# A change to a kernel

A Trainium2 kernel in Tile for eight cores. Each change is traced through the code before it is run; then its result is given, and at the end why.

## The inputs

From the reference program:

~~~python
kernel_name = 'mk_xattn_seq_d2_seqx_r4_65af5c'
~~~

The reference program's inputs, by name, type and shape, before any split over the cores:

~~~text
x: bfloat16 [4, 1024, 256]
ctx_1024: bfloat16 [4, 154, 256]
L0_xattn_Wq1: bfloat16 [256, 256]
L0_xattn_Wkv1: bfloat16 [256, 512]
L0_xattn_Wo1: bfloat16 [256, 256]
L0_xattn_bo1: bfloat16 [256]
L0_xattn_Wq2: bfloat16 [256, 256]
L0_xattn_Wkv2: bfloat16 [256, 512]
L0_xattn_Wo2: bfloat16 [256, 256]
L0_xattn_bo2: bfloat16 [256]
L0_xattn_Wff1: bfloat16 [256, 2048]
L0_xattn_bff1: bfloat16 [2048]
L0_xattn_Wff2: bfloat16 [1024, 256]
L0_xattn_bff2: bfloat16 [256]
L0_xattn_ln1_s: bfloat16 [256]
L0_xattn_ln1_b: bfloat16 [256]
L0_xattn_ln2_s: bfloat16 [256]
L0_xattn_ln2_b: bfloat16 [256]
L0_xattn_ln3_s: bfloat16 [256]
L0_xattn_ln3_b: bfloat16 [256]
L1_xattn_Wq: bfloat16 [256, 256]
L1_xattn_bq: bfloat16 [256]
L1_xattn_Wk: bfloat16 [256, 256]
L1_xattn_bk: bfloat16 [256]
L1_xattn_Wv: bfloat16 [256, 256]
L1_xattn_bv: bfloat16 [256]
~~~

## The kernel

This version passes the check below.

~~~python
from collections import deque
from concourse import mybir, bass
F32 = mybir.dt.float32
BF = mybir.dt.bfloat16
I32 = mybir.dt.int32
U32 = mybir.dt.uint32
AF = mybir.ActivationFunctionType
ALU = mybir.AluOpType
AX = mybir.AxisListType
ET = mybir.EngineType
EPS = 1e-5
NK = 154
LIMIT = 60.0
def input_shard_spec():
    return {
        "x": (("core_a", "core_b"), None, None),
        "ctx_1024": (("core_a", "core_b"), None, None),
    }
class Item:
    def __init__(self, scores, act, after, pe=0.26, cost=0.905, after_pe=None, after_dve=0.0, needs=None, keys=()):
        self.keys = keys
        self.needs = needs
        self.scores, self.act, self.after = scores, act, after
        self.pe, self.cost, self.after_pe, self.after_dve = pe, cost, after_pe, after_dve
        self.stream = None
class Flow:
    SEM, SWITCH = 0.1, 0.11
    def __init__(self):
        self.pe = self.act = self.dve = 0.0
        self.streams, self.extra = [], deque()
        self.slots = deque([0.0, 0.0], maxlen=2)
        self.banks = deque([0.0, 0.0], maxlen=2)
        self.mode = None
        self.made, self.fresh, self.at = set(), [], {}
        self.pool = 0.0
        self.immediate = self.last = False
    def add(self, gen, rank=1, delay=0.0):
        s = [gen, self.pe + delay, rank]
        self.streams.append(s)
        return s
    def use_pe(self, dt, after, mode):
        start = max(self.pe, after) + (self.SWITCH if mode != self.mode else 0.0)
        self.mode = mode
        self.pe = start + dt
        return self.pe + self.SEM
    def step(self, s):
        try:
            y = next(s[0])
        except StopIteration:
            self.streams.remove(s)
            return
        if isinstance(y, list):
            self.extra.extend(y)
            y[-1].stream = s
            s[1] = float("inf")
            return
        pe, act, dve, lat = y
        t = s[1]
        if pe:
            t = self.use_pe(pe, max(t, self.banks[0]), "m")
        if act:
            self.act = max(self.act, t) + act
            t = self.act + self.SEM
        if dve:
            self.dve = max(self.dve, t) + dve
            t = self.dve + self.SEM
        if pe:
            self.banks.append(t)
        for key in self.fresh:
            self.at[key] = t
        self.fresh.clear()
        s[1] = t + lat if lat or s[2] else self.pe
    def make(self, key):
        self.made.add(key)
        self.fresh.append(key)
    def use_pool(self, dt, after):
        self.pool = max(self.pool, after) + dt
        return self.pool - after + self.SEM
    def need(self, stream, *what):
        while not self.made.issuperset(what):
            self.step(stream)
    def issue(self, it):
        it.scores()
        t = self.use_pe(it.pe, self.slots[0], "s")
        it.act()
        self.act = max(self.act, t) + it.cost
        end = self.act + self.SEM
        if it.after_pe is None:
            it.after()
            if it.after_dve:
                self.dve = max(self.dve, end) + it.after_dve
                end = self.dve + self.SEM
            self.slots.append(end)
        else:
            self.slots.append(end)
            self.pending.append((end, it))
        if it.stream is not None:
            it.stream[1] = end
    def run(self, items=()):
        items, self.pending = deque(items), deque()
        while items or self.extra or self.pending or self.streams:
            if not items and not self.pending and not self.last:
                self.last = True
                self.tail()
            now = self.pe + 0.02
            choice = []
            if items or self.extra:
                q = self.extra if self.extra else items
                known = self.made.issuperset(q[0].keys)
                t = max([self.slots[0]] + [self.at.get(k, 0.0) for k in q[0].keys])
                if known or not self.streams:
                    choice.append((t, 0, lambda: self.issue(q.popleft())))
            if self.pending:
                end, it = self.pending[0]
                if it.needs in self.made or not self.streams or len(self.pending) > 5:
                    choice.append((max(end, self.at.get(it.needs, 0.0)), 1, self.finish))
            for s in self.streams:
                if s[1] < float("inf"):
                    choice.append((s[1], 2 + s[2], lambda s=s: self.step(s)))
            ready = [c for c in choice if c[0] <= now]
            if ready:
                min(ready, key=lambda c: (c[1], c[0]))[2]()
                continue
            t = min(c[0] for c in choice)
            self.pe = max(self.pe, t)
    def finish(self):
        end, it = self.pending.popleft()
        if it.after():
            t = self.use_pe(it.after_pe, end, "v")
            if it.after_dve:
                self.dve = max(self.dve, t) + it.after_dve
    def request(self, *its):
        if self.immediate:
            for it in its:
                it.scores()
                it.act()
                it.after()
        else:
            yield list(its)
def kernel(tc, ins, outs):
    nc = tc.nc
    pid = nc.sync.partition_id()
    half = pid % 2
    W = lambda n: ins["L0_xattn_" + n]
    L = lambda n: ins["L1_xattn_" + n]
    flow = Flow()
    lead = []
    with (
        tc.sbuf_pool(name="const", bufs=1) as cp,
        tc.sbuf_pool(name="work", bufs=1) as wk,
        tc.sbuf_pool(name="pbuf", bufs=10) as pp,
        tc.psum_pool(name="spool", bufs=2) as sp,
        tc.psum_pool(name="upool", bufs=2) as up,
        tc.psum_pool(name="mpool", bufs=2) as mp,
    ):
        mm = nc.tensor.matmul
        tp = nc.tensor.transpose
        wide = [False]
        turn = [0]
        def ps(dt=F32):
            n = 512 if dt == F32 else 1024
            if wide[0]:
                turn[0] += 1
                if turn[0] % 2:
                    return up.tile([128, n], dt, name="mu", tag="u")
            return mp.tile([128, n], dt, name="m", tag="m")
        xv = ins["x"][0]
        x_all = cp.tile([128, 8, 256], BF, name="x_all")
        own = xv[bass.ds(half * 512, 512), :].rearrange("(p t) f -> p t f", p=128)
        oth = xv[bass.ds((1 - half) * 512, 512), :].rearrange("(p t) f -> p t f", p=128)
        for i in range(2):
            nc.sync.dma_start(out=x_all[:, 2 * i : 2 * i + 2, :], in_=own[:, 2 * i : 2 * i + 2, :])
        nc.sync.dma_start(out=x_all[:, 4:8, :], in_=oth)
        def colvec(name, ap, eng):
            t = cp.tile([128, 2], BF, name=name)
            eng.dma_start(out=t[:], in_=ap.rearrange("(k p) -> p k", p=128))
            return t
        def wload(name, ap, kt, n, eng):
            t = cp.tile([128, kt, n], BF, name=name)
            eng.dma_start(out=t[:], in_=ap.rearrange("(k p) n -> p k n", p=128))
            return t
        def bcast(name, ap):
            t = cp.tile([128, 256], BF, name=name)
            nc.sync.dma_start(out=t[:], in_=ap.rearrange("(o n) -> o n", o=1).broadcast_to([128, 256]))
            return t
        wkv1 = wload("wkv1", W("Wkv1"), 2, 512, nc.scalar)
        wq1 = wload("wq1", W("Wq1"), 2, 256, nc.scalar)
        s1 = colvec("s1", W("ln1_s"), nc.scalar)
        b1 = colvec("b1", W("ln1_b"), nc.scalar)
        ctx = cp.tile([128, 2, 256], BF, name="ctx")
        nc.sync.dma_start(out=ctx[:, 0, :], in_=ins["ctx_1024"][0][0:128, :])
        nc.vector.memset(ctx[:, 1, :].bitcast(U32), 0)
        nc.sync.dma_start(out=ctx[0:26, 1, :], in_=ins["ctx_1024"][0][128:154, :])
        wkv2 = wload("wkv2", W("Wkv2"), 2, 512, nc.sync)
        wq2 = wload("wq2", W("Wq2"), 2, 256, nc.sync)
        wkL = wload("wkL", L("Wk"), 2, 256, nc.sync)
        wqL = cp.tile([128, 2, 257], BF, name="wqL")
        nc.sync.dma_start(out=wqL[:, :, 0:256], in_=L("Wq").rearrange("(k p) n -> p k n", p=128))
        nc.sync.dma_start(out=wqL[:, :, 256], in_=L("bq").rearrange("(k p) -> p k", p=128))
        wvL = wload("wvL", L("Wv"), 2, 256, nc.sync)
        bv = bcast("bv", L("bv"))
        bo1 = bcast("bo1", W("bo1"))
        ident = cp.tile([128, 128], BF, name="ident")
        ones = cp.tile([128, 256], BF, name="ones")
        epsc = cp.tile([128, 1], F32, name="epsc")
        mhalf = cp.tile([128, 2], F32, name="mhalf")
        va = [cp.tile([128, 2, 16, 32], BF, name=f"va{i}") for i in range(4)]
        wk1p = cp.tile([128, 2, 16, 32], BF, name="wk1p")
        wq1p = cp.tile([128, 2, 16, 32], BF, name="wq1p")
        wk2p = cp.tile([128, 2, 16, 32], BF, name="wk2p")
        wq2p = cp.tile([128, 2, 16, 32], BF, name="wq2p")
        wo1 = cp.tile([128, 4, 256], BF, name="wo1")
        wo2 = cp.tile([128, 4, 256], BF, name="wo2")
        bff1 = cp.tile([128, 2048], BF, name="bff1")
        def pad(dst, w, eng):
            eng.tensor_copy(dst[:, :, :, 0:16], w.rearrange("p k (h i) -> p k h i", i=16))
        zT = [cp.tile([128, 2, 256], BF, name=f"zT{i}") for i in range(4)]
        z1 = {}
        mv1 = cp.tile([128, 8, 2], F32, name="mv1")
        kq0 = [cp.tile([128, 2, 256], BF, name=f"kq0{g}") for g in range(4)]
        kTt = [[cp.tile([128, 2, 256], BF, name=f"kT{i}{gg}") for gg in range(2)] for i in range(1, 4)]
        q1t = [cp.tile([128, 2, 256], BF, name=f"q1{gg}") for gg in range(2)]
        qp = [cp.tile([128, 2, 4, 256], BF, name=f"qp{c}") for c in range(2)]
        def pad_q(c, gs):
            for j in range(4):
                r = slice(32 * j, 32 * j + 32)
                if c == 0:
                    for g in gs:
                        nc.vector.tensor_copy(qp[c][r, j % 2, g, :], kq0[g][r, 1, :])
                else:
                    nc.vector.tensor_copy(qp[c][r, j % 2, gs[0] : gs[-1] + 1, :], q1t[gs[0] // 2][r, :, :])
        def kT(i, g):
            return kq0[g][:, 0, :] if i == 0 else kTt[i - 1][g // 2][:, g % 2, :]
        def qT(c, g):
            return kq0[g][:, 1, :] if c == 0 else q1t[g // 2][:, g % 2, :]
        def ln1_stats(i):
            for t in range(2 * i, 2 * i + 2):
                st = wk.tile([128, 6], F32, name="st", tag="st", bufs=4)
                nc.vector.bn_stats(st[:], x_all[:, t, :])
                nc.vector.bn_aggr(mv1[:, t, :], st[:])
        def rstd_pow(var, n, tag):
            rs = wk.tile([128, n], F32, name="rs" + tag, tag="rs" + tag, bufs=2)
            ve = wk.tile([128, n], F32, name="ve" + tag, tag="ve" + tag, bufs=2)
            nc.vector.tensor_scalar(ve[:], var, EPS, None, op0=ALU.add)
            nc.gpsimd.tensor_tensor(rs[:], ve[:], mhalf[:, 0:n], op=ALU.pow)
            return rs
        def ln1_apply(i, eng, rs):
            z1[i] = wk.tile([128, 2, 256], BF, name="z1", tag="z1", bufs=2)
            for j in range(2):
                t = 2 * i + j
                eng.tensor_scalar(z1[i][:, j, :], x_all[:, t, :], mv1[:, t, 0:1], rs[:, j : j + 1], op0=ALU.subtract, op1=ALU.mult)
        def ln1_transpose(i, act=False):
            pt = ps(BF)[:, 0:512].rearrange("p (k n) -> p k n", k=2)
            for j in range(2):
                for k in range(2):
                    tp(pt[:, k, j * 128 : (j + 1) * 128], z1[i][:, j, k * 128 : (k + 1) * 128], ident[:])
            for k in range(2):
                if act and k:
                    nc.scalar.activation(zT[i][:, k, :], pt[:, k, :], AF.Identity, scale=s1f[:, k : k + 1], bias=b1f[:, k : k + 1])
                else:
                    nc.vector.tensor_scalar(zT[i][:, k, :], pt[:, k, :], s1[:, k : k + 1], b1[:, k : k + 1], op0=ALU.mult, op1=ALU.add)
        def proj(dst, parts):
            pk = ps().rearrange("p (a n) -> p a n", a=2)
            for a, (w, g, i) in enumerate(parts):
                for k in range(2):
                    mm(pk[:, a, :], lhsT=w[:, k, 4 * g : 4 * g + 4, :], rhs=zT[i][:, k, :], start=k == 0, stop=k == 1)
            return pk
        def proj_kq0(g):
            pk = proj(None, [(wk1p, g, 0), (wq1p, g, 0)])
            nc.scalar.copy(kq0[g][:, 0, :], pk[:, 0, :])
            nc.vector.tensor_copy(kq0[g][:, 1, :], pk[:, 1, :])
            flow.act += 0.26
            pad_q(0, [g])
            flow.make(("k", 0, g // 2, g))
        def proj_k(i, gg):
            pk = proj(None, [(wk1p, 2 * gg, i), (wk1p, 2 * gg + 1, i)])
            nc.vector.tensor_copy(kTt[i - 1][gg][:], pk)
            flow.make(("k", i, gg))
        def proj_q1(gg):
            pk = proj(None, [(wq1p, 2 * gg, 1), (wq1p, 2 * gg + 1, 1)])
            nc.vector.tensor_copy(q1t[gg][:], pk)
            pad_q(1, [2 * gg, 2 * gg + 1])
            flow.make(("q1", gg))
        def proj_v(i):
            pv = ps().rearrange("p (j n) -> p j n", j=2)
            for j in range(2):
                for k in range(2):
                    mm(pv[:, j, :], lhsT=zT[i][:, k, j * 128 : (j + 1) * 128], rhs=wkv1[:, k, 256:512], start=k == 0, stop=k == 1)
            nc.vector.tensor_copy(va[i][:, :, :, 0:16], pv.rearrange("p j (h d) -> p j h d", d=16))
            flow.make(("v", i))
        todo = []
        def attn1_items(n, kp_major, ub, done, shift=None):
            c, qs = n // 2, slice(n % 2 * 128, n % 2 * 128 + 128)
            order = [(g, kp) for kp in range(4) for g in range(4)] if kp_major else [(g, kp) for g in range(4) for kp in range(4)]
            utile, left = {}, {g: 4 for g in range(4)}
            span = 4 if kp_major else 2
            def values(g, kp, pt):
                flow.need(lead[0], ("v", kp))
                b, a = divmod(g, span)
                if b not in utile:
                    utile[b] = up.tile([128, 512], F32, name="u", tag="u")
                u = utile[b][:, 128 * a : 128 * a + 128]
                for kk in range(2):
                    for j in range(4):
                        mm(
                            u[32 * j : 32 * j + 32, :],
                            lhsT=va[kp][:, kk, 4 * g + j, :],
                            rhs=pt[:, j // 2, j % 2, kk, :],
                            start=left[g] == 4 and kk == 0 and a == 0,
                            stop=left[g] == 1 and kk == 1,
                            skip_group_check=True,
                        )
                left[g] -= 1
                if g % span == span - 1 and left[g] == 0:
                    gs = list(range(g + 1 - span, g + 1))
                    nc.vector.tensor_copy(ub[:, gs[0] : g + 1, :], utile[b][:, 0 : 128 * span].rearrange("p (a n) -> p a n", a=span))
                    done(gs)
            def make(g, kp):
                box = {}
                keys = [("k", 0, g // 2, g) if kp == 0 else ("k", kp, g // 2)]
                if c == 1:
                    keys.append(("q1", g // 2))
                def scores():
                    flow.need(lead[0], *keys)
                    st = sp.tile([128, 2, 2, 2, 128], F32, name="s", tag="s")
                    box["s"] = st
                    for kk in range(2):
                        for j in (0, 2, 1, 3):
                            r = slice(64 * (j // 2), 64 * (j // 2) + 64)
                            o = st[:, j // 2, j % 2, kk, :]
                            mm(o, lhsT=kT(kp, g)[r, kk * 128 : (kk + 1) * 128], rhs=qp[c][r, j % 2, g, qs], start=True, stop=shift is None)
                            if shift is not None:
                                mm(o, lhsT=shift[0][:, 4 * g + j, :], rhs=shift[1][:], start=False, stop=True)
                def act():
                    p = pp.tile([128, 2, 2, 2, 128], BF, name="p", tag="p")
                    nc.scalar.activation(p[:], box["s"][:], AF.Exp, scale=0.125)
                    box["p"] = p
                def after():
                    todo.append(lambda: values(g, kp, box["p"]))
                    if len(todo) < 4:
                        return False
                    for v in todo:
                        v()
                    todo.clear()
                    return True
                return Item(scores, act, after, after_pe=0.53, after_dve=0.35 if kp == 3 and g % span == span - 1 else 0.0, needs=("v", kp), keys=keys)
            return [make(g, kp) for g, kp in order]
        cT = cp.tile([128, 2, 160], BF, name="cT")
        cTr = cp.tile([128, 2, 4, 32], BF, name="cTr")
        k2T = cp.tile([128, 4, 160], BF, name="k2T")
        k2r = cp.tile([128, 16, 32], BF, name="k2r")
        k2a = cp.tile([128, 2, 4, 128], BF, name="k2a")
        v2a = cp.tile([128, 16, 32], BF, name="v2a")
        v2r = cp.tile([128, 4, 128], BF, name="v2r")
        tailmask = cp.tile([128, 32], BF, name="tailmask")
        mrow = cp.tile([128, 4, 32], BF, name="mrow")
        m1T = cp.tile([128, 2, 257], BF, name="m1T")
        aL = cp.tile([128, 2, 160], BF, name="aL")
        c0 = cp.tile([128, 160], BF, name="c0")
        vL = cp.tile([128, 2, 256], BF, name="vL")
        wvLT = cp.tile([128, 2, 256], BF, name="wvLT")
        xb1 = cp.tile([128, 4, 256], F32, name="xb1")
        spread = cp.tile([16, 512], BF, name="spread")
        selh = cp.tile([128, 32], BF, name="selh")
        p3s = [cp.tile([128, 160], BF, name=f"p3{t}") for t in range(4)]
        box = {}
        def idle(n):
            d = ps()
            for _ in range(n):
                mm(d[:, 0:256], lhsT=ones[:, 0:128], rhs=ones[:], start=True, stop=True)
        def tail():
            wide[0] = True
            for s in flow.streams:
                s[2] = 2.3 - s[2] if 1 <= s[2] < 1.5 else 1.15
            flow.banks = deque([0.0] * 4, maxlen=4)
        flow.idle, flow.tail = idle, tail
        def pool_fills():
            g = nc.gpsimd
            g.memset(wk2p[:, :, :, 16:32], 0.0)
            pad(wk2p, wkv2[:, :, 0:256], g)
            g.memset(qp[1][:].bitcast(U32), 0)
            g.memset(k2r[:].bitcast(U32), 0)
            g.memset(k2a[:].bitcast(U32), 0)
            g.memset(v2a[:, :, 16:32], 1.0)
            g.memset(v2r[:], 0.0)
            g.memset(mrow[:], 0.0)
            g.memset(mrow[0:1, :, 0:26], 1.0)
            g.memset(c0[:], 0.0)
        def pool_late():
            g = nc.gpsimd
            for t in range(4):
                g.tensor_tensor(xb1[:, t, :], x_all[:, t, :], bo1[:], op=ALU.add)
            g.memset(spread[:], 1.0)
            g.affine_select(out=spread[:], in_=spread[:], pattern=[[1, 512]], compare_op=ALU.is_ge, fill=0.0, base=0, channel_multiplier=-32)
            g.affine_select(out=spread[:], in_=spread[:], pattern=[[-1, 512]], compare_op=ALU.is_ge, fill=0.0, base=31, channel_multiplier=32)
            g.memset(wq2p[:, :, :, 16:32], 0.0)
            pad(wq2p, wq2[:], g)
            g.memset(selh[:], 1.0)
            g.affine_select(out=selh[:], in_=selh[:], pattern=[[-32, 32]], compare_op=ALU.is_ge, fill=0.0, base=0, channel_multiplier=1)
            g.affine_select(out=selh[:], in_=selh[:], pattern=[[32, 32]], compare_op=ALU.is_ge, fill=0.0, base=31, channel_multiplier=-1)
            for v in ("s2", "b2", "s3", "b3"):
                f = cp.tile([128, 2], F32, name=v + "f")
                g.tensor_copy(f[:], box[v][:])
                box[v] = f
            for t in range(4):
                g.memset(p3s[t][:, NK:160], 0.0)
        def late_loads():
            for t, ap in ((wo1, W("Wo1")), (wo2, W("Wo2"))):
                nc.gpsimd.memset(t[:].bitcast(U32), 0)
                v = ap.rearrange("(g j i) n -> j i g n", j=4, i=16)
                for j in range(4):
                    nc.sync.dma_start(out=t[32 * j : 32 * j + 16, :, :], in_=v[j])
                if t is wo1:
                    box["s2"], box["b2"] = colvec("s2", W("ln2_s"), nc.sync), colvec("b2", W("ln2_b"), nc.sync)
            box["s3"], box["b3"] = colvec("s3", W("ln3_s"), nc.sync), colvec("b3", W("ln3_b"), nc.sync)
            box["bo2"] = bcast("bo2", W("bo2"))
            box["bff2"] = bcast("bff2", W("bff2"))
            box["wff1"] = wload("wff1", W("Wff1"), 2, 2048, nc.sync)
            box["wff2"] = wload("wff2", W("Wff2"), 8, 256, nc.sync)
            nc.gpsimd.memset(bff1[:].bitcast(U32), 0)
            nc.sync.dma_start(out=bff1[0:1, :], in_=W("bff1").rearrange("(o n) -> o n", o=1))
        def ctx_side():
            pt = ps(BF)[:, 0:320].rearrange("p (k n) -> p k n", k=2)
            for k in range(2):
                tp(pt[:, k, 0:128], ctx[:, 0, k * 128 : (k + 1) * 128], ident[:])
                tp(pt[:, k, 128:160], ctx[0:32, 1, k * 128 : (k + 1) * 128], ident[0:32, 0:32])
            nc.vector.tensor_copy(cT[:], pt)
            for j in range(4):
                nc.vector.tensor_copy(cTr[:, :, j, :], cT[:, :, 128:160])
            yield 0.3, 0, 0.4, 0
            for gg in range(2):
                pk = ps()[:, 0:320].rearrange("p (a n) -> p a n", a=2)
                for a in range(2):
                    g = 2 * gg + a
                    for k in range(2):
                        mm(pk[:, a, :], lhsT=wk2p[:, k, 4 * g : 4 * g + 4, :], rhs=cT[:, k, :], start=k == 0, stop=k == 1)
                nc.vector.tensor_copy(k2T[:, 2 * gg : 2 * gg + 2, :], pk)
                yield 0.33, 0, 0.4, 0
            for j in range(4):
                r = slice(32 * j, 32 * j + 32)
                nc.gpsimd.tensor_copy(k2r[r, j:16:4, :], k2T[r, :, 128:160])
                nc.gpsimd.tensor_copy(k2a[r, j % 2, :, :], k2T[r, :, 0:128])
            pv = ps()[:, 0:256]
            for k in range(2):
                mm(pv, lhsT=cT[:, k, 0:128], rhs=wkv2[:, k, 256:512], start=k == 0, stop=k == 1)
            nc.vector.tensor_copy(v2a[:, :, 0:16], pv.rearrange("p (h d) -> p h d", d=16))
            yield 0.27, 0, 0.33, 0.6
            pv = ps()
            for k in range(2):
                mm(pv[:, 0:256], lhsT=cTr[:, k, :, :], rhs=wkv2[:, k, 256:512], start=k == 0, stop=k == 1)
            mm(pv[:, 256:288], lhsT=mrow[:], rhs=ones[:, 0:32], start=True, stop=True)
            nc.vector.tensor_copy(tailmask[:], pv[:, 256:288])
            v = pv[:, 0:256].rearrange("p (g h d) -> p g h d", g=4, d=16)
            for j in range(4):
                r = slice(32 * j, 32 * j + 32)
                nc.vector.tensor_copy(v2r[r, :, 32 * j : 32 * j + 16], v[r, :, j, :])
                for g in range(4):
                    nc.gpsimd.tensor_copy(v2r[r, g, 32 * j + 16 : 32 * j + 32], tailmask[r, 0:16])
            yield 0.4, 0, 0.65, 1.0
            flow.made.add("ctx2")
            for f in range(2):
                pm = ps()
                for g in range(2):
                    mm(pm[:, 0:257], lhsT=wkL[:, g, f * 128 : (f + 1) * 128], rhs=wqL[:, g, :], start=g == 0, stop=g == 1)
                nc.vector.tensor_copy(m1T[:, f, :], pm[:, 0:257])
                yield 0.27, 0, 0.33, 0
            pt = ps(BF)[:, 0:512].rearrange("p (k n) -> p k n", k=2)
            for k in range(2):
                for g in range(2):
                    tp(pt[:, k, g * 128 : (g + 1) * 128], wvL[:, g, k * 128 : (k + 1) * 128], ident[:])
            nc.vector.tensor_copy(wvLT[:], pt)
            yield 0.3, 0, 0.33, 0
            pa = ps()
            for f in range(2):
                for k in range(2):
                    mm(pa[:, 160 * f : 160 * f + 160], lhsT=m1T[:, k, f * 128 : (f + 1) * 128], rhs=cT[:, k, :], start=k == 0, stop=k == 1)
            for k in range(2):
                mm(pa[0:1, 320:480], lhsT=m1T[:, k, 256:257], rhs=cT[:, k, :], start=k == 0, stop=k == 1)
            nc.vector.tensor_copy(aL[:], pa[:, 0:320].rearrange("p (f n) -> p f n", f=2))
            nc.vector.tensor_copy(c0[0:1, :], pa[0:1, 320:480])
            yield 0.5, 0, 0.65, 0
            pv = ps().rearrange("p (i n) -> p i n", i=2)
            for i, n in ((0, 128), (1, 32)):
                for k in range(2):
                    mm(pv[0:n, i, :], lhsT=cT[:, k, i * 128 : i * 128 + n], rhs=wvLT[:, k, :], start=k == 0, stop=k == 1)
            for i, n in ((0, 128), (1, 32)):
                nc.vector.tensor_tensor(vL[0:n, i, :], pv[0:n, i, :], bv[0:n, :], op=ALU.add)
            yield 0.55, 0, 0.7, 0
            flow.made.add("ctx")
        mxk = cp.tile([128, 4], F32, name="mxk")
        mxq = cp.tile([128, 2], F32, name="mxq")
        mx2 = cp.tile([128, 8], F32, name="mx2")
        def norm_max(dst, srcs, n):
            sqs = []
            for ap in srcs:
                m = ap.shape[1]
                sq = wk.tile([128, m, n], BF, name="sq", tag=f"sq{m}_{n}", bufs=5 - m if m < 4 else 2)
                sqs += [sq[:, a, :] for a in range(m)]
                for a in range(0, m, 2):
                    r = slice(a, min(m, a + 2))
                    if flow.last and flow.act < flow.dve:
                        nc.scalar.square(sq[:, r, :], ap[:, r, :])
                        yield 0, 0.05 + 0.0009 * n * (r.stop - a), 0, 0
                    else:
                        nc.vector.tensor_tensor(sq[:, r, :], ap[:, r, :], ap[:, r, :], op=ALU.mult)
                        yield 0, 0, 0.0008 * n * (r.stop - a), 0
            if not flow.last:
                yield 0, 0, 0, 1.0
            pm = ps()[:, 0:n]
            for g in range(4):
                mm(pm[32 * g : 32 * g + 32, :], lhsT=selh[:], rhs=sqs[g], start=True, stop=True)
            nc.vector.tensor_reduce(dst, pm, axis=AX.X, op=ALU.max)
            yield 0.25, 0, 0.3, 0
        def until(what):
            while what not in flow.made:
                yield 0, 0, 0, 0.5
        def guard1():
            yield from until("ctx2")
            for i in range(4):
                srcs = [kq0[g][:, 0:1, :] for g in range(4)] if i == 0 else [kTt[i - 1][gg][:] for gg in range(2)]
                yield from norm_max(mxk[:, i : i + 1], srcs, 256)
            yield from norm_max(mxq[:, 0:1], [kq0[g][:, 1:2, :] for g in range(4)], 256)
            yield from norm_max(mxq[:, 1:2], [q1t[gg][:] for gg in range(2)], 256)
            yield from norm_max(mx2[:, 0:1], [k2T[:]], 160)
        flag = cp.tile([1, 2], I32, name="flag")
        bounds = [0]
        def counted(gen):
            yield from gen
            bounds[0] += 1
            if bounds[0] == 5:
                yield from verdict()
        def verdict():
            t = wk.tile([128, 8], F32, name="vd", tag="vd")
            nc.vector.tensor_reduce(t[:, 0:1], mxk[:], axis=AX.X, op=ALU.max)
            nc.vector.tensor_reduce(t[:, 1:2], mxq[:], axis=AX.X, op=ALU.max)
            nc.vector.tensor_reduce(t[:, 2:3], mx2[:, 1:5], axis=AX.X, op=ALU.max)
            nc.vector.tensor_tensor(t[:, 3:4], t[:, 0:1], t[:, 1:2], op=ALU.mult)
            nc.vector.tensor_tensor(t[:, 4:5], mx2[:, 0:1], t[:, 2:3], op=ALU.mult)
            ok = wk.tile([128, 2], BF, name="vok", tag="vok")
            nc.vector.tensor_scalar(ok[:], t[:, 3:5], (8.0 * LIMIT) ** 2, None, op0=ALU.is_le)
            pm = ps()
            mm(pm[0:1, 0:2], lhsT=ones[:, 0:1], rhs=ok[:], start=True, stop=True)
            nok = wk.tile([1, 2], F32, name="nok", tag="nok")
            nc.vector.tensor_copy(nok[:], pm[0:1, 0:2])
            nc.vector.tensor_scalar(flag[:, 0:1], nok[:, 0:1], nok[:, 1:2], None, op0=ALU.add)
            yield 0.1, 0, 0.2, 0
        def evac(dst, src, dt, scale=None, bias=None):
            if flow.last and flow.act + dt < flow.dve + dt:
                if scale is None:
                    nc.scalar.copy(dst, src)
                else:
                    nc.scalar.activation(dst, src, AF.Identity, scale=scale, bias=bias)
                return dt, 0
            if scale is None:
                nc.vector.tensor_copy(dst, src)
            else:
                nc.vector.tensor_scalar(dst, src, scale, bias, op0=ALU.mult, op1=ALU.add)
            return 0, dt
        o_all = cp.tile([128, 4, 256], BF, name="o_all")
        every = cp.tile([128, 8, 4, 256], BF, name="every")
        def normalize(us, aT, n):
            G, T = us.shape[1], n // 128
            sm = ps()
            for t in range(T):
                for g in range(G):
                    c = 4 * (t * G + g)
                    mm(sm[:, c : c + 4], lhsT=us[:, g, t * 128 : (t + 1) * 128], rhs=ident[:, 16:128:32], start=True, stop=True)
            rc = wk.tile([128, T, 4 * G], BF, name="rc", tag=f"rc{G}{T}", bufs=3)
            with nc.allow_low_precision(reason="softmax normalizer in bf16"):
                nc.vector.reciprocal(rc[:], sm[:, 0 : 4 * T * G].rearrange("p (t h) -> p t h", t=T))
            yield 0.08, 0, 0.17, 0
            pr = ps(BF)
            for t in range(T):
                tp(pr[0 : 4 * G, t * 128 : (t + 1) * 128], rc[:, t, :], ident[:])
            rT = wk.tile([4 * G, n], BF, name="rT", tag=f"rT{G}{n}", bufs=3)
            a, d = evac(rT[:], pr[0 : 4 * G, 0:n], 0.2)
            yield 0.1, a, d, 0
            rb = ps()
            for g in range(G):
                mm(rb[:, g * n : (g + 1) * n], lhsT=spread[0 : 4 * G, g * 128 : (g + 1) * 128], rhs=rT[:], start=True, stop=True)
            nc.vector.tensor_tensor(aT, us, rb[:, 0 : G * n].rearrange("p (g n) -> p g n", g=G), op=ALU.mult)
            yield 0.07 * G, 0, 0.15 * G, 0
        def layer_norm_T(xr, s, b, zzT, sfx):
            mv = wk.tile([128, 2], F32, name="mv", tag="mv" + sfx, bufs=2)
            st = wk.tile([128, 6], F32, name="st", tag="st", bufs=4)
            nc.vector.bn_stats(st[:], xr[:])
            nc.vector.bn_aggr(mv[:], st[:])
            rs = rstd_pow(mv[:, 1:2], 1, "l" + sfx)
            yield 0.53, 0, 0.85, max(0.7, flow.use_pool(0.55, max(flow.pe, flow.dve) + 0.85))
            zz = wk.tile([128, 256], BF, name="zz", tag="zz" + sfx, bufs=2)
            nc.vector.tensor_scalar(zz[:], xr[:], mv[:, 0:1], rs[:], op0=ALU.subtract, op1=ALU.mult)
            yield 0, 0, 0.33, 0
            pt = ps(BF)
            for k in range(2):
                tp(pt[:, k * 128 : (k + 1) * 128], zz[:, k * 128 : (k + 1) * 128], ident[:])
            ad = [evac(zzT[:, k, :], pt[:, k * 128 : (k + 1) * 128], 0.26, s[:, k : k + 1], b[:, k : k + 1]) for k in range(2)]
            yield 0.15, ad[0][0] + ad[1][0], ad[0][1] + ad[1][1], 0
        def out_proj(aT, wo, res, xr):
            po = ps()[:, 0:256]
            for g in range(4):
                mm(po, lhsT=aT[:, g, :], rhs=wo[:, g, :], start=g == 0, stop=g == 3)
            nc.vector.tensor_tensor(xr[:], po, res, op=ALU.add)
        def post(n, aT, sel=None):
            c, t = n // 2, n % 2
            sfx = str(n)
            x1 = wk.tile([128, 256], F32, name="x1", tag="x1" + sfx)
            out_proj(aT[:], wo1, xb1[:, 2 * c + t, :], x1)
            zzT = wk.tile([128, 2, 128], BF, name="zzT", tag="zzT" + sfx, bufs=2)
            yield from layer_norm_T(x1, box["s2"], box["b2"], zzT, sfx)
            nc.gpsimd.tensor_tensor(x1[:], x1[:], box["bo2"][:], op=ALU.add)
            flow.use_pool(0.63, flow.dve)
            q2 = wk.tile([128, 4, 128], BF, name="q2", tag="q2" + sfx)
            pq = ps().rearrange("p (g n) -> p g n", g=4)
            for g in range(4):
                for k in range(2):
                    mm(pq[:, g, :], lhsT=wq2p[:, k, 4 * g : 4 * g + 4, :], rhs=zzT[:, k, :], start=k == 0, stop=k == 1)
            a, d = evac(q2[:], pq, 0.55)
            yield 0.53, a, d, 0
            mT = None
            yield from until("ctx2")
            if sel is None:
                flow.add(counted(norm_max(mx2[:, 1 + n : 2 + n], [q2[:]], 128)), rank=1.15 if flow.last else 3)
            else:
                m2 = wk.tile([128, 16], BF, name="m2", tag="m2")
                for h in range(16):
                    r = slice(32 * (h % 4), 32 * (h % 4) + 32)
                    sx = ps()[:, 0:NK]
                    mm(sx, lhsT=q2[r, h // 4, :], rhs=k2T[r, h // 4, 0:NK], start=True, stop=True)
                    nc.vector.tensor_reduce(m2[:, h : h + 1], sx, axis=AX.X, op=ALU.max, negate=True)
                pt = ps(BF)[0:16, 0:128]
                tp(pt, m2[:], ident[:])
                mT = wk.tile([16, 128], BF, name="mT2", tag="mT2")
                nc.vector.tensor_copy(mT[:], pt)
            last = mT is None
            pr = wk.tile([128, 4, 128], BF, name="pr", tag="pr" + sfx)
            sr = ps().rearrange("p (g n) -> p g n", g=4)
            for g in range(4):
                mm(sr[:, g, :], lhsT=k2r[:, 4 * g : 4 * g + 4, :], rhs=q2[:, g, :], start=True, stop=last)
                if not last:
                    mm(sr[:, g, :], lhsT=spread[:, g * 128 : (g + 1) * 128], rhs=mT[:], start=False, stop=True)
            nc.scalar.activation(pr[:], sr, AF.Exp, scale=0.125)
            yield 0.27, 0.48, 0, 0
            p2 = []
            def make(gg):
                bx = {}
                def scores():
                    s = sp.tile([128, 2, 4, 128], F32, name="s", tag="s")
                    bx["s"] = s
                    for a in range(2):
                        g = 2 * gg + a
                        for j in (0, 2, 1, 3):
                            r = slice(64 * (j // 2), 64 * (j // 2) + 64)
                            mm(s[:, j // 2, 2 * a + j % 2, :], lhsT=k2a[r, j % 2, g, :], rhs=q2[r, g, :], start=True, stop=last)
                            if not last:
                                mm(s[:, j // 2, 2 * a + j % 2, :], lhsT=sel[:, 4 * g + j, :], rhs=mT[:], start=False, stop=True)
                def act():
                    p = pp.tile([128, 2, 4, 128], BF, name="p", tag="p")
                    nc.scalar.activation(p[:], bx["s"][:], AF.Exp, scale=0.125)
                    p2.append(p)
                return Item(scores, act, lambda: None)
            yield from flow.request(make(0), make(1))
            us = wk.tile([128, 4, 128], BF, name="us2", tag="us2" + sfx)
            u = ps().rearrange("p (g n) -> p g n", g=4)
            for g in range(4):
                mm(u[:, g, :], lhsT=v2r[:, g, :], rhs=pr[:, g, :], start=g == 0, stop=True, skip_group_check=True)
            for g in range(4):
                for j in range(4):
                    mm(u[32 * j : 32 * j + 32, g, :], lhsT=v2a[:, 4 * g + j, :], rhs=p2[g // 2][:, j // 2, 2 * (g % 2) + j % 2, :], start=False, stop=True, skip_group_check=True)
            a, d = evac(us[:], u, 0.55)
            yield 0.55, a, d, 0
            yield from normalize(us[:], us[:], 128)
            x2 = wk.tile([128, 256], F32, name="x2", tag="x2" + sfx)
            out_proj(us[:], wo2, x1[:], x2)
            zzT = wk.tile([128, 2, 128], BF, name="zzT", tag="zzT" + sfx, bufs=2)
            yield from layer_norm_T(x2, box["s3"], box["b3"], zzT, sfx)
            nc.gpsimd.tensor_tensor(x2[:], x2[:], box["bff2"][:], op=ALU.add)
            flow.use_pool(0.63, flow.dve)
            hT = wk.tile([128, 8, 128], BF, name="hT", tag="hT" + sfx)
            def make_ff(fp):
                bx = {}
                def scores():
                    pf = sp.tile([128, 2, 4, 128], F32, name="s", tag="s")
                    bx["s"] = pf
                    for w, off in ((0, 1024), (1, 0)):
                        for i in range(2):
                            col = off + (2 * fp + i) * 128
                            mm(pf[:, w, i, :], lhsT=bff1[:, col : col + 128], rhs=ones[:, 0:128], start=True, stop=False)
                            for k in range(2):
                                mm(pf[:, w, i, :], lhsT=box["wff1"][:, k, col : col + 128], rhs=zzT[:, k, :], start=False, stop=k == 1)
                def act():
                    th = wk.tile([128, 2, 128], BF, name="th", tag="th" + sfx, bufs=2)
                    nc.scalar.activation(th[:], bx["s"][:, 0, 0:2, :], AF.Tanh, scale=0.851)
                    bx["th"] = th
                def after():
                    a = wk.tile([128, 2, 128], BF, name="ga", tag="ga" + sfx, bufs=2)
                    nc.vector.scalar_tensor_tensor(a[:], bx["th"][:], 1.0, bx["s"][:, 0, 0:2, :], op0=ALU.add, op1=ALU.mult)
                    nc.vector.tensor_tensor(hT[:, 2 * fp : 2 * fp + 2, :], a[:], bx["s"][:, 1, 0:2, :], op=ALU.mult)
                return Item(scores, act, after, pe=0.8, cost=0.265, after_dve=0.68)
            if flow.last:
                yield from flow.request(*(make_ff(fp) for fp in range(4)))
            else:
                for fp in range(4):
                    yield from flow.request(make_ff(fp))
            x3b = wk.tile([128, 256], BF, name="x3b", tag="x3b" + sfx)
            pf = ps()[:, 0:256]
            for f in range(8):
                mm(pf, lhsT=hT[:, f, :], rhs=box["wff2"][:, f, :], start=f == 0, stop=f == 7)
            nc.vector.scalar_tensor_tensor(x3b[:], pf, 0.5, x2[:], op0=ALU.mult, op1=ALU.add)
            yield 1.05, 0, 0.34, 0
            pt = ps(BF)[:, 0:256]
            for k in range(2):
                tp(pt[:, k * 128 : (k + 1) * 128], x3b[:, k * 128 : (k + 1) * 128], ident[:])
            x3T = wk.tile([128, 256], BF, name="x3T", tag="x3T" + sfx)
            a, d = evac(x3T[:], pt, 0.3)
            yield 0.15, a, d, 0
            yield from until("ctx")
            s = ps()[:, 0:NK]
            mm(s, lhsT=ones[:, 0:128], rhs=c0[:, 0:NK], start=True, stop=False)
            for k in range(2):
                mm(s, lhsT=x3T[:, k * 128 : (k + 1) * 128], rhs=aL[:, k, 0:NK], start=False, stop=k == 1)
            nm = wk.tile([128, 1], F32, name="nm", tag="nm" + sfx)
            nc.vector.tensor_reduce(nm[:], s, axis=AX.X, op=ALU.max, negate=True)
            p3 = p3s[n]
            sm = wk.tile([128, 1], F32, name="sm", tag="sm" + sfx)
            nc.scalar.activation(p3[:, 0:NK], s, AF.Exp, bias=nm[:], accum_out=sm[:])
            ri = wk.tile([128, 1], F32, name="ri", tag="ri" + sfx)
            nc.vector.reciprocal(ri[:], sm[:])
            yield 0.25, 0.4, 0.35, 0.2
            pt2 = ps(BF)
            tp(pt2[:, 0:128], p3[:, 0:128], ident[:])
            tp(pt2[0:32, 128:256], p3[:, 128:160], ident[:])
            p3T = wk.tile([128, 256], BF, name="p3T", tag="p3T" + sfx)
            evac(p3T[:, 0:128], pt2[:, 0:128], 0.15)
            a, d = evac(p3T[0:32, 128:256], pt2[0:32, 128:256], 0.15)
            yield 0.15, 2 * a, 2 * d, 0
            pf2 = ps()[:, 0:256]
            mm(pf2, lhsT=p3T[:, 0:128], rhs=vL[:, 0, :], start=True, stop=False)
            mm(pf2, lhsT=p3T[0:32, 128:256], rhs=vL[0:32, 1, :], start=False, stop=True)
            nc.vector.scalar_tensor_tensor(o_all[:, 2 * c + t, :], pf2, ri[:], x3b[:], op0=ALU.mult, op1=ALU.add)
            yield 0.27, 0, 0.34, 0
        ub = [cp.tile([128, 4, 128], BF, name=f"ub{n}") for n in range(4)]
        aT = [cp.tile([128, 4, 128], BF, name=f"aT{n}") for n in range(4)]
        s1f = cp.tile([128, 2], F32, name="s1f")
        b1f = cp.tile([128, 2], F32, name="b1f")
        def finish_groups(n):
            count = [0]
            def after(gs):
                us, dst = ub[n][:, gs[0] : gs[-1] + 1, :], aT[n][:, gs[0] : gs[-1] + 1, :]
                def run():
                    yield 0, 0, 0, 0.9
                    yield from until("late")
                    yield from normalize(us, dst, 128)
                    count[0] += len(gs)
                    if count[0] == 4:
                        flow.add(post(n, aT[n]), rank=1.3 - 0.1 * n if flow.last else 1 + 0.1 * n)
                flow.add(run(), rank=1)
            return after
        rs = {}
        def stats(i):
            ln1_stats(i)
            rs[i] = rstd_pow(mv1[:, 2 * i : 2 * i + 2, 1], 2, f"p{i}")
        def first():
            proj_kq0(2)
            yield 0.53, 0, 1.0, 0
            ln1_transpose(1)
            yield 0.3, 0, 0.75, 0
            proj_kq0(3)
            yield 0.53, 0, 1.0, 0
            proj_v(0)
            yield 0.53, 0, 0.6, 0
            proj_k(1, 0)
            yield 0.53, 0, 0.6, 0
            proj_k(1, 1)
            yield 0.53, 0, 0.6, 0
            ln1_apply(2, nc.vector, rs[2])
            yield 0, 0, 0.55, 0
            proj_v(1)
            yield 0.53, 0, 0.6, 0.05
            ln1_transpose(2)
            yield 0.3, 0, 0.75, 0.05
            proj_k(2, 0)
            yield 0.53, 0, 0.6, 0
            stats(3)
            pool_fills()
            late_loads()
            pool_late()
            flow.made.add("late")
            yield 0, 0, 1.2, 0
            proj_k(2, 1)
            yield 0.53, 0, 0.6, 0
            ln1_apply(3, nc.vector, rs[3])
            yield 0, 0, 0.55, 0
            proj_v(2)
            yield 0.53, 0, 0.6, 0.05
            ln1_transpose(3)
            yield 0.3, 0, 0.75, 0.05
            proj_k(3, 0)
            yield 0.53, 0, 0.6, 0
            proj_k(3, 1)
            yield 0.53, 0, 0.6, 0
            proj_v(3)
            yield 0.53, 0, 0.6, 0
            for gg in range(2):
                proj_q1(gg)
                yield 0.53, 0, 1.4, 0
            flow.add(ctx_side(), rank=0.5)
        with tc.manual_schedule(engines={ET.PE, ET.Activation, ET.DVE, ET.Pool}):
            nc.vector.memset(ones[:], 1.0)
            nc.vector.memset(epsc[:], EPS)
            nc.vector.memset(mhalf[:], -0.5)
            nc.gpsimd.memset(wq1p[:, :, :, 16:32], 0.0)
            nc.gpsimd.affine_select(out=ident[:], in_=ones[:, 0:128], pattern=[[-1, 128]], compare_op=ALU.is_equal, fill=0.0, base=0, channel_multiplier=1)
            nc.vector.memset(wk1p[:, :, :, 16:32], 0.0)
            nc.gpsimd.memset(qp[0][:].bitcast(U32), 0)
            nc.vector.memset(va[0][:, :, :, 16:32], 1.0)
            pad(wq1p, wq1[:], nc.gpsimd)
            nc.gpsimd.tensor_copy(s1f[:], s1[:])
            nc.gpsimd.tensor_copy(b1f[:], b1[:])
            for i in range(1, 4):
                nc.gpsimd.memset(va[i][:, :, :, 16:32], 1.0)
            wide[0] = True
            warm = ps()
            for _ in range(26):
                mm(warm[:, 0:256], lhsT=ones[:, 0:128], rhs=ones[:], start=True, stop=True)
            ln1_stats(0)
            sd = wk.tile([128, 2], F32, name="sd", tag="sd")
            nc.scalar.activation(sd[:], mv1[:, 0:2, 1], AF.Sqrt, bias=epsc[:])
            dummy = wk.tile([128, 1], F32, name="dummy", tag="dummy")
            nc.scalar.activation(dummy[:], epsc[:], AF.Exp)
            rs0 = wk.tile([128, 2], F32, name="rsq", tag="rsq")
            pad(wk1p, wkv1[:, :, 0:256], nc.vector)
            nc.vector.reciprocal(rs0[:], sd[:])
            ln1_apply(0, nc.vector, rs0)
            ln1_transpose(0, act=True)
            stats(1)
            idle(4)
            pk = proj(None, [(wk1p, 0, 0), (wq1p, 0, 0)])
            idle(10)
            nc.vector.tensor_copy(kq0[0][:, 0, :], pk[:, 0, :])
            nc.scalar.copy(kq0[0][:, 1, :], pk[:, 1, :])
            pad_q(0, [0])
            ln1_apply(1, nc.vector, rs[1])
            stats(2)
            flow.made.add(("k", 0, 0, 0))
            wide[0] = False
            lead.append(flow.add(first(), rank=0))
            items = [it for pair in zip(*(attn1_items(n, True, ub[n], finish_groups(n)) for n in range(2))) for it in pair]
            ahead = items[1].scores
            def second():
                ahead()
                proj_kq0(1)
                flow.pe += 0.5
                flow.dve = max(flow.dve, flow.pe + 0.15) + 1.1
                flow.at[("k", 0, 0, 1)] = flow.dve + 0.15
                flow.fresh.clear()
            items[1].scores = second
            flow.add(counted(guard1()), rank=3, delay=28.0)
            for n in range(2, 4):
                items += attn1_items(n, False, ub[n], finish_groups(n))
            flow.pe = flow.act = 10.0
            flow.dve = 11.4
            flow.run(items)
            assert bounds[0] == 5
        count = nc.values_load(flag[0:1, 0:1], min_val=0, max_val=256)
        with tc.If(count < 256):
            flow.immediate = True
            sel = x_all[0:16, :, :].rearrange("p t f -> p (t f)").rearrange("p (h n) -> p h n", h=16)
            nc.gpsimd.memset(sel, 1.0)
            nc.gpsimd.affine_select(out=sel, in_=sel, pattern=[[-1, 16], [0, 128]], compare_op=ALU.is_equal, fill=0.0, base=0, channel_multiplier=1)
            for n in range(4):
                c, qs = n // 2, slice(n % 2 * 128, n % 2 * 128 + 128)
                m1 = wk.tile([128, 16], BF, name="m1", tag="m1")
                for h in range(16):
                    r = slice(32 * (h % 4), 32 * (h % 4) + 32)
                    s = sp.tile([128, 4, 256], F32, name="s", tag="s")
                    for i in range(4):
                        mm(s[:, i, :], lhsT=qT(c, h // 4)[r, qs], rhs=kT(i, h // 4)[r, :], start=True, stop=True)
                    nc.vector.tensor_reduce(m1[:, h : h + 1], s[:].rearrange("p a n -> p (a n)"), axis=AX.X, op=ALU.max, negate=True)
                pt = ps(BF)[0:16, 0:128]
                tp(pt, m1[:], ident[:])
                mT = wk.tile([16, 128], BF, name="mT", tag="mT")
                nc.vector.tensor_copy(mT[:], pt)
                for it in attn1_items(n, False, ub[n], lambda gs: None, (sel, mT)):
                    it.scores()
                    it.act()
                    it.after()
                for _ in normalize(ub[n][:], aT[n][:], 128):
                    pass
                for _ in post(n, aT[n], sel):
                    pass
        ov = outs[0].rearrange("b s f -> (b s) f").rearrange("(r p t) f -> p r t f", r=8, p=128)
        with tc.collective(replica_groups=[list(range(8))], shared_outs=[every[:]], sems=2) as cc:
            for c, sem in enumerate(cc.sems):
                r = slice(2 * c, 2 * c + 2)
                cc.remote_dma_broadcast_einops(every[:, :, r, :], o_all[:, r, :], remote_sem=sem, repeat="R p t f -> S p R t f")
            for c, sem in enumerate(cc.sems):
                r = slice(2 * c, 2 * c + 2)
                cc.wait_inc(sem, 16, acquire=[every[:, :, r, :]])
                nc.sync.dma_start(out=ov[:, :, r, :].rearrange("p r t f -> p r (t f)"), in_=every[:, :, r, :].rearrange("p r t f -> p r (t f)"))
~~~

## The check

Each version is built for the chip and then run in the instruction-level simulator with its race detector on. The run must end, and the outputs must be finite and agree with the reference within bounds. A version can fail by a data race, a semaphore race, a deadlock, NaN or inf, wrong values, a read of memory that it has not written, or a refusal by the build. The simulator fills memory that was never written with NaN and refuses most reads of bytes that still belong to an earlier tile. Tile gives a tile its slot at its first write; tiles of one tag take their slots in the order in which the code first writes them, while other ready work may be reordered; a deadlock over slots is found when the kernel is built.

## Change 1, to the kernel above

~~~diff
--- before.py
+++ after.py
@@ -371,7 +371,8 @@
         def tail():
             wide[0] = True
             for s in flow.streams:
-                s[2] = 2.3 - s[2] if 1 <= s[2] < 1.5 else 1.15
+                if s[2] >= 1:
+                    s[2] = 2.3 - s[2] if s[2] < 1.5 else 1.15
             flow.banks = deque([0.0] * 4, maxlen=4)
         flow.idle, flow.tail = idle, tail
         def pool_fills():
@@ -494,7 +495,7 @@
             sqs = []
             for ap in srcs:
                 m = ap.shape[1]
-                sq = wk.tile([128, m, n], BF, name="sq", tag=f"sq{m}_{n}", bufs=5 - m if m < 4 else 2)
+                sq = wk.tile([128, m, n], BF, name="sq", tag=f"sq{m}_{n}", bufs=5 - m if m < 4 else 4 if n == 128 else 1)
                 sqs += [sq[:, a, :] for a in range(m)]
                 for a in range(0, m, 2):
                     r = slice(a, min(m, a + 2))
@@ -515,12 +516,13 @@
             while what not in flow.made:
                 yield 0, 0, 0, 0.5
         def guard1():
-            yield from until("ctx2")
+            yield from until(("q1", 1))
             for i in range(4):
                 srcs = [kq0[g][:, 0:1, :] for g in range(4)] if i == 0 else [kTt[i - 1][gg][:] for gg in range(2)]
                 yield from norm_max(mxk[:, i : i + 1], srcs, 256)
             yield from norm_max(mxq[:, 0:1], [kq0[g][:, 1:2, :] for g in range(4)], 256)
             yield from norm_max(mxq[:, 1:2], [q1t[gg][:] for gg in range(2)], 256)
+            yield from until("ctx2")
             yield from norm_max(mx2[:, 0:1], [k2T[:]], 160)
         flag = cp.tile([1, 2], I32, name="flag")
         bounds = [0]
@@ -753,7 +755,7 @@
                     count[0] += len(gs)
                     if count[0] == 4:
                         flow.add(post(n, aT[n]), rank=1.3 - 0.1 * n if flow.last else 1 + 0.1 * n)
-                flow.add(run(), rank=1)
+                flow.add(run(), rank=0.95)
             return after
         rs = {}
         def stats(i):
~~~

### Trace

1. Hunks in order.
 - `tail()`: a stream of rank below 1 keeps its rank; it used to get 1.15.
 - `norm_max`: tag `sq4_128` goes from 2 to 4 slots and `sq4_160` from 2 to 1. `sq1_256` (4) and `sq2_256` (3) stay.
 - `guard1`: waits for `("q1", 1)` first, and for `"ctx2"` only before `k2T`.
 - `run()` in `finish_groups`: rank 1 becomes 0.95.

2. Tail ranks. Streams below 1 are `first` (0), `ctx_side` (0.5) and now `run` (0.95). Can rank alone starve or hang the loop? A step moves `s[1]` forward, and `until` adds 0.5 per poll, so a polling stream soon leaves `ready`. `s[1] = t + lat if lat or s[2] else self.pe` treats 0.95 as true, as it treated 1. Closed for progress.

3. Emission order on PE, DVE and Activation does change. Which tiles live over a yield, so that a new order could make a later write wait for a reader emitted afterwards?
 - Each `ps()` tile is written and evacuated within one step: `sm`, `pr`, `rb`, `pq`, `sr`, `u`, `pt2`, `pf2` and the projections.
 - `utile` does cross steps, in tag `u`. `ps()` takes from `u` only once `wide[0]` is set by `tail()`, with `items` and `pending` empty. 64 items divide by 4, so `todo` is empty too and every `utile` has been copied out.
 PSUM closes for any rank order.

4. `rc` and `rT` cross a yield, with 3 slots. Tag `rc21` serves n=2 and n=3, two `run` streams each, so four are possible on paper. Previously a remaining `run` was flipped to 1.3 in the tail; now 0.95 puts it ahead of posts, so its transpose follows sooner. Tag `rc41` serves n=0, n=1 and the `us2` normalizations. Four posts would have to stand between `reciprocal` and `tp` together, while posts 0 and 1 start some 32 items earlier. Even then the early `tp` needs only an already emitted `rc`, a bank and the PE work written before it, so a fourth write need not close a cycle, unless that PE work waits for DVE work behind the write. Low remaining risk; the exact order depends on the time model.

5. `p` has 10 slots. `todo` holds at most 3 between flushes, `pending` is short once `needs` is made, and each post between request and `u` holds 2. Two such posts give 4 + 3 + about 2 = 9. Three at one instant is a narrow window. No new consumer was added.

6. `sq` slots.
 - i=0 writes four `sq1_256` tiles, then four matmuls read them; `mxq[:, 0:1]` comes after those matmuls in the same generator. Four slots suffice.
 - i=1..3 and `q1t` write two `sq2_256` tiles each against 3 slots.
 - `k2T` is m=4, n=160: one allocation in all, so one slot is enough.
 - `q2` is m=4, n=128: four calls, possibly concurrent over yields. Four slots remove any slot wait.
 The nested conditional parses as `5 - m` for m<4, then 4 for n=128, else 1.

7. Does the earlier guard read unwritten data? `flow.make(("q1", gg))` follows the copy into `q1t[gg]`, and gg=1 is last. By then `first` has emitted `proj_kq0(2)`, `proj_kq0(3)` and all `proj_k`. `kq0[1]` comes from `second()`, the scores of `items[1]`, whose key `("k", 0, 0, 0)` is made before `run`. `selh` is filled in `pool_late()`, before `proj_k(2, 1)` in `first`. `k2T` still has `until("ctx2")` in front. No early read.

8. Does `ctx2` still arrive? `first` adds `ctx_side` when it ends, and that makes `"ctx2"` without needing the guard. `bounds[0] == 5` is still guard plus four `q2` bounds, and `verdict` runs after the fifth, with `mxk`, `mxq` and `mx2[:, 0:5]` written.

9. Space: +2048 − 1280 = +768 bytes per partition. With 32-byte rounding:
 - const: 110976 with `s2`..`b3` and their f32 copies, +1024 (`bo2`, `bff2`) +8192 +4096 = 124288.
 - `p`: 10 × 2048 = 20480, giving 144768.
 - work, shared: `z1` 2048, `sq` 2048+3072+4096+1280, `rT` 1536, the small ones 1472: 15552.
 - work, per post: 13088 × 4 = 52352.
 Total 212672. The Trainium skill puts usable SBUF at about 208 KiB on trn2, that is 212992. It fits narrowly, and only because `sq4_160` dropped to one slot. Hidden allocations of the builder are not in the printed lines.

10. Weighing. Data order and arithmetic are unchanged. The riskiest new access is the early read of `selh` and `kq0`, closed by `pool_late()` and `second()` preceding `proj_q1(1)`. What remains is the narrow space margin and a reordering that meets a slot limit. The forecast is a pass.

Verdict before the run: it passes the check (chance of passing: 77 in 100).

### Result

The version passed the check.

## Why change 1 passed

A near version deadlocked:

~~~text
concourse.bass_interp.DeadlockException: Deadlock detected!
Tile sq_2107 (needed by I-2108, InstTensorTensor from kernel.py::506) is waiting for a slot of tag 'sq4_128' of pool 'work' (bufs=2); all of that tag's slots are held by sq_1938, sq_1940.
If the tiles on a line above must be live at the same time, raise bufs= for their tag or give some of them another tag.
Core 0, ins I-2125, InstTensorTensor from kernel.py::583 deadlocked waiting for instruction I-2108, InstTensorTensor from kernel.py::506 to start in instruction I-2125
[cut]
~~~

From that version to this one:

~~~diff
--- before.py
+++ after.py
@@ -496,5 +496,5 @@
             for ap in srcs:
                 m = ap.shape[1]
-                sq = wk.tile([128, m, n], BF, name="sq", tag=f"sq{m}_{n}", bufs=5 - m if m < 4 else 2)
+                sq = wk.tile([128, m, n], BF, name="sq", tag=f"sq{m}_{n}", bufs=5 - m if m < 4 else 4 if n == 128 else 1)
                 sqs += [sq[:, a, :] for a in range(m)]
                 for a in range(0, m, 2):
~~~

The place most likely to break is tag `sq4_128`. `post` starts `counted(norm_max(mx2[:, 1 + n : 2 + n], [q2[:]], 128))` for each n. `norm_max` writes its `sq` in pieces with a yield after each, and the matmuls that read `sq` are issued only in a later step. Other streams, the next post's bound among them, can run in between, so several `sq` tiles can be open together.

The near version had two slots. Its message says that `sq_2107`, needed by I-2108, waits while `sq_1938` and `sq_1940` hold both, and that I-2125 waits behind I-2108. The engines' order is fixed by `tc.manual_schedule`, so the readers that would free a slot likely stand behind work that waits for I-2108; the message does not print those readers.

The differing line gives `4 if n == 128`. Only n = 0 to 3 reach that call, because the fallback arm passes `sel`, so four slots serve four tiles and none is reused. `sq4_160` is used once, for `k2T`, so its single slot is enough. The rule, from the code and the message, for straight code: a tag is safe with as many slots as tiles held open at once in the issued order; with fewer, a write waits for a slot, and it deadlocks when the reader that would free one cannot run before it. The unchanged kernel passed with two slots, likely because its order never opened a third; no printed line enforces that.

On a chip. No chip run of this version is shown, and a pass in the simulator leaves that open.

The trace in hindsight. Step 6 decided it: "four calls, possibly concurrent over yields. Four slots remove any slot wait." Step 10 then named another place, `selh` and `kq0`, as riskiest.

Step 3 is false in "`ps()` takes from `u` only once `wide[0]` is set by `tail()`": `wide[0] = True` also stands before `warm = ps()`, and is cleared before `lead.append`. Those tiles precede every `utile`.

The totals of step 9 recount: 124288 + 20480 + 15552 + 52352 = 212672, narrowly within about 208 KiB. The pass settles the space doubt and, for this order, the slot doubts of steps 4 and 5, which rested on guesses about the time model.

To carry over. When a change reorders generator streams, count for each tag the tiles that can lie between their first write and the step that issues their last reader. Here, one slot for each of the four calls removes the dependence on order.
